# A change to a kernel

A Trainium2 kernel in Tile for eight cores. Each change is traced through the code before it is run; then its result is given, and at the end why.

## The inputs

From the reference program:

~~~python
kernel_name = 'mk_decoder_postln_d1_seqx_r8_5c6ec9'
~~~

The reference program's inputs, by name, type and shape, before any split over the cores:

~~~text
x: bfloat16 [16, 64, 256]
ctx_1024: bfloat16 [16, 64, 128]
L0_attn_Wq: bfloat16 [256, 256]
L0_attn_Wk: bfloat16 [256, 256]
L0_attn_Wv: bfloat16 [256, 256]
L0_attn_Wo: bfloat16 [256, 256]
L0_attn_Wbeta: bfloat16 [256, 16]
L0_attn_ln_w: bfloat16 [16, 16]
L0_attn_ln_b: bfloat16 [16, 16]
L0_attn_Wg1: bfloat16 [256, 16]
L0_attn_Wg2: bfloat16 [16, 256]
L0_attn_norm_w: bfloat16 [256]
L0_xattn_Wq: bfloat16 [256, 2048]
L0_xattn_Wk: bfloat16 [128, 2048]
L0_xattn_Wv: bfloat16 [128, 2048]
L0_xattn_Wo: bfloat16 [2048, 256]
L0_xattn_gq: bfloat16 [128]
L0_xattn_gk: bfloat16 [128]
L0_ffn_w_gate_up: bfloat16 [1408, 256]
L0_ffn_w_down: bfloat16 [256, 704]
~~~

## The kernel

This version passes the check below. Parts that the changes do not touch are left out, as marked.

~~~python
from contextlib import ExitStack, contextmanager
import numpy as np
import ml_dtypes
from concourse import mybir
import concourse.bass as bass
F32 = mybir.dt.float32
BF = mybir.dt.bfloat16
AF = mybir.ActivationFunctionType
OP = mybir.AluOpType
AX = mybir.AxisListType
ENG = mybir.EngineType
MAGIC = 12582912.0
# ... lines 13 to 20 left out
def bc(ap, shape):
    return ap.to_broadcast(shape)
def kernel(tc, ins, outs):
    nc = tc.nc
    V, S, G, T = nc.vector, nc.scalar, nc.gpsimd, nc.tensor
    out = outs[0]
    idx = np.arange(128)
    p16 = idx % 16
    same = (idx[:, None] // 16) == (idx[None, :] // 16)
    trim = np.ones((128, 64), np.float32)
    trim[:, 0:16] = p16[:, None] <= np.arange(16)[None, :]
    cen = (p16[:, None] == np.arange(16)[None, :]) - 1.0 / 16
    selg = np.zeros((128, 128), np.float32)
    selg[idx // 16, idx] = 1.0
    onec = np.zeros((128, 79), np.float32)
    onec[:, [15, 47]] = 1.0
    sel2 = (idx[:, None] % 32) == np.arange(16)[None, :]
    table = np.concatenate([np.eye(128), same, trim, cen, selg, onec, sel2], axis=1).astype(ml_dtypes.bfloat16)
    ctab = nc.inline_tensor(table, name="ctab")
    etab = nc.inline_tensor(np.eye(128).astype(np.float32), name="etab")
    with tc.tile_pool(name="w", bufs=1) as W, tc.tile_pool(name="ps", bufs=1, space=bass.MemoryType.PSUM) as P:
        def sb(shape, dt=F32, name=None):
            return W.tile(shape, dt, name=name)
        _n = [0]
        def ps(dt=F32, n=512, parts=128, tag="g"):
            _n[0] += 1
            return P.tile([parts, n], dt, name=f"{tag}{_n[0]}", tag=tag, bufs={"g": 4, "x": 2}[tag])
        kp = lambda nm: ins[nm][:, :].rearrange("(k p) n -> p k n", p=128)
        hb = lambda nm: ins[nm][:, :].rearrange("(h g) e -> (g e) h", h=2)
        x_sb = sb([128, 256], BF, "x_sb")
        nc.sync.dma_start(out=x_sb[:], in_=ins["x"][:, :, :].rearrange("b t f -> (b t) f"))
        ct = sb([128, 559], BF, "ct")
        nc.scalar.dma_start(out=ct[:], in_=ctab[:, :])
        ident, bdmask, trimask, cenm = ct[:, 0:128], ct[:, 128:256], ct[:, 256:320], ct[:, 320:336]
        selg, onec, sel2 = ct[0:8, 336:464], ct[:, 464:543], ct[0:64, 543:559]
        wk = sb([128, 2, 256], BF, "wk")
        nc.sync.dma_start(out=wk[:], in_=kp("L0_attn_Wk"))
        wbeta = sb([128, 2, 16], BF, "wbeta")
        nc.scalar.dma_start(out=wbeta[:], in_=kp("L0_attn_Wbeta"))
# ... lines 60 to 67 stand in the diff
        w2 = sb([32, 704], BF, "w2")
        nc.sync.dma_start(out=w2[:], in_=ins["L0_ffn_w_down"][:, :])
        wq = sb([128, 2, 256], BF, "wq")
# ... lines 71 to 76 stand in the diff
        nc.gpsimd.dma_start(out=wg2[:], in_=ins["L0_attn_Wg2"][:, :])
        ctx_sb = sb([128, 128], BF, "ctx_sb")
        nc.sync.dma_start(out=ctx_sb[:], in_=ins["ctx_1024"][:, :, :].rearrange("b t f -> (b t) f"))
        xwk = sb([128, 2048], BF, "xwk")
        nc.sync.dma_start(out=xwk[:], in_=ins["L0_xattn_Wk"][:, :])
        gq = sb([128, 1], BF, "gq")
        nc.gpsimd.dma_start(out=gq[:], in_=ins["L0_xattn_gq"][:].rearrange("(p o) -> p o", o=1))
        gk = sb([128, 1], BF, "gk")
        nc.gpsimd.dma_start(out=gk[:], in_=ins["L0_xattn_gk"][:].rearrange("(p o) -> p o", o=1))
        nw = sb([128, 2], BF, "nw")
        nc.gpsimd.dma_start(out=nw[:], in_=ins["L0_attn_norm_w"][:].rearrange("(j r) -> r j", j=2))
# ... lines 88 to 90 left out
        nc.sync.dma_start(out=xwv[:], in_=ins["L0_xattn_Wv"][:, :])
# ... lines 92 to 94 left out
        nc.sync.dma_start(out=xwo[:], in_=ins["L0_xattn_Wo"][:, :].rearrange("(h p) n -> p h n", p=128))
        eyef = sb([128, 128], F32, "eyef")
        nc.sync.dma_start(out=eyef[:], in_=etab[:, :])
        def const(val, nm, dt=F32):
            t = sb([128, 1], dt, nm)
            G.memset(t[:], val)
            return t
        eps6 = const(1e-6, "eps6")
        eps5 = const(1e-5, "eps5")
        ones = const(1.0, "ones", BF)
        nmag = const(-MAGIC, "nmag")
        nl128 = const(-float(np.log(128.0)), "nl128")
        ln2 = const(float(np.log(2.0)), "ln2")
        def rsqrt(outap, inap, scale, eps, tmp):
            S.activation(tmp, inap, AF.Ln, bias=eps, scale=scale)
            return S.activation(outap, tmp, AF.Exp, scale=-0.5)
        def sigmoid(outap, inap, clampt, bias=0.0):
            V.tensor_scalar(clampt, inap, -1.0, 40.0, OP.mult, OP.min)
            S.activation(clampt, clampt, AF.Exp)
            S.activation(clampt, clampt, AF.Ln, bias=1.0)
            return S.activation(outap, clampt, AF.Exp, scale=-1.0, bias=bias)
        H2 = lambda ap, fh: ap.rearrange("p (c f x) -> p c f x", c=4, f=2)[:, :, fh, :]
        C = lambda t, c: t[:, 64 * c:64 * c + 64]
        fe = lambda ap: ap.rearrange("p (f e) -> p f e", f=4)
        b16 = lambda ap: bc(ap.unsqueeze(2), [128, 4, 16])
        bd = lambda nm, cs: {c: sb([128, 4, 128], BF, f"{nm}{c}") for c in cs}
        t0b, keb, knb, vb = bd("t0b", range(4)), bd("keb", range(4)), bd("knb", (1, 2, 3)), bd("vb", range(4))
        v4 = [sb([128, 64], BF, f"v{c}") for c in range(4)]
        aq = [sb([128, 4, 4 - c, 16], BF, f"aq{c}") for c in range(4)]
        ch = {c: sb([128, 3, 64], F32, f"ch{c}") for c in (1, 2, 3)}
        akk = {(a, c): sb([128, 4, 128], BF, f"akk{a}{c}") for c in (1, 2, 3) for a in range(c)}
        M = {}
        def proj(p, off, lhs):
            for fh in range(2):
                for k in range(2):
                    T.matmul(H2(p[:, off:off + 256], fh), lhs(k, fh), xT[:, k, :], start=k == 0, stop=k == 1)
        def expand(eng, dst, src):
            return eng.tensor_tensor(out=dst[:].rearrange("p f (g d) -> p f g d", g=8),
                                     in0=bc(src.rearrange("p (f d) -> p f d", f=4).unsqueeze(2), [128, 4, 8, 16]),
# ... lines 134 to 156 stand in the diff
            pav = pa[:, 0:64 * n].rearrange("p (f x) -> p f x", f=4)
            for f in range(4):
                T.matmul(pav[:, f, :], keb[c][:, f, :], qTn[:].rearrange("p (c f t) -> p c f t", c=4, f=4)[:, c:4, f, :], start=True, stop=True)
            return lambda: V.tensor_tensor(out=aq[c][:].rearrange("p f c t -> p f (c t)"), in0=pav,
                                           in1=bc(trimask[:, 0:16 * n].unsqueeze(1), [128, 4, 16 * n]), op=OP.mult)
        def mm_o(c):
            for f in range(4):
                fs = slice(16 * f, 16 * f + 16)
                if c < 3:
# ... lines 166 to 175 stand in the diff
            V.tensor_reduce(out=s1[:], in_=fe(pb[:, 0, :]), op=OP.add, axis=AX.X)
            lt = sb([128, 4], F32, f"lt{c}")
            rR = sb([128, 2, 4], F32, f"rR{c}")
            S.activation(lt[:], s1[:], AF.Ln, bias=eps6[:], scale=1.0 / 16)
            S.activation(rR[:, 1, :], lt[:], AF.Exp, scale=-1.0)
            M["s", c] = S.activation(rR[:, 0, :], lt[:], AF.Exp, scale=-0.5)
            act()
            V.tensor_tensor(out=pb[:, 3, :], in0=pb[:, 0, :], in1=ch[c][:, 0, :], op=OP.mult)
            s3 = sb([128, 3, 4], F32, f"s3{c}")
            V.tensor_reduce(out=s3[:].rearrange("p k f -> p (k f)"), in_=pb[:, 1:4, :].rearrange("p k (f e) -> p (k f) e", f=4),
                            op=OP.add, axis=AX.X)
            V.scalar_tensor_tensor(out=fe(ch[c][:, 2, :]), in0=b16(s3[:, 0, :]), scalar=-1.0 / 16, in1=fe(pb[:, 1, :]), op0=OP.mult, op1=OP.add)
            hide()
            wt = sb([128, 2, 4], F32, f"wt{c}")
            wz = sb([128, 4], F32, f"wz{c}")
            pz = sb([128, 2, 64], F32, f"pz{c}")
            V.scalar_tensor_tensor(out=wt[:], in0=s3[:, 1:3, :], scalar=1.0 / 16, in1=rR[:], op0=OP.mult, op1=OP.mult)
            V.tensor_tensor(out=pz[:].rearrange("p k (f e) -> p k f e", f=4), in0=ch[c][:, 1:3, :].rearrange("p k (f e) -> p k f e", f=4),
                            in1=bc(rR[:].unsqueeze(3), [128, 2, 4, 16]), op=OP.mult)
# ... lines 195 to 201 stand in the diff
        tr = sb([128, 4, 256], F32, "tr")
        ogT = sb([128, 2, 2, 4, 16], BF, "ogT")
        def post(lo, hi):
            n = hi - lo
            cs = slice(64 * lo, 64 * hi)
            pQf = (pQ if lo == 0 else pQ3)[:, 0:n, :].rearrange("p c x -> p (c x)")
            ov = lambda t: t.rearrange("p (c f t) -> p c f t", c=n, f=4)
            S.activation(sqb[:, 0, cs], pQf, AF.Square)
            pr = ps()
            T.matmul(pr[:, 0:64 * n], bdmask, sqb[:, 0, cs], start=True, stop=True)
            yield
            V.tensor_tensor(out=og[:, cs], in0=pQf, in1=wsig[:, cs], op=OP.mult)
            yield
            rsqrt(tr[:, 1, cs], pr[:, 0:64 * n], 1.0 / 16, eps6[:], tr[:, 0, cs])
            yield
            V.tensor_tensor(out=og[:, cs], in0=og[:, cs], in1=tr[:, 1, cs], op=OP.mult)
            V.tensor_tensor(out=og[:, cs], in0=og[:, cs], in1=qbs[:, cs], op=OP.add)
            yield
            S.activation(sqb[:, 1, cs], og[:, cs], AF.Square)
            pr = ps()
            T.matmul(pr[:, 0:64 * n], bdmask, sqb[:, 1, cs], start=True, stop=True)
            yield
            rsqrt(tr[:, 3, cs], pr[:, 0:64 * n], 1.0 / 16, eps6[:], tr[:, 2, cs])
            yield
            V.tensor_tensor(out=ogT[:, :, :, lo:hi, :].rearrange("p f b c t -> p c (f b) t"), in0=ov(og[:, cs]), in1=ov(tr[:, 3, cs]), op=OP.mult)
            yield
        cT = sb([128, 128], BF, "cT")
        gqk = sb([128, 1], F32, "gqk")
        kTr = sb([128, 16, 128], BF, "kTr")
        xsq = sb([128, 16, 128], BF, "xsq")
        kTx = sb([128, 16, 128], BF, "kTx")
        vN = sb([128, 2, 8, 128], BF, "vN")
        hs = lambda t, g: t[:, 4 * g:4 * g + 4, :].rearrange("p h x -> p (h x)")
        def mm_k(g):
            pk = ps(tag="x")
            for i in range(4):
                h = 4 * g + i
# ... lines 239 to 245 stand in the diff
        def mm_kb(g):
            pk = ps(tag="x")
            for i in range(4):
                T.matmul(pk[:, 128 * i:128 * i + 128], bc(sel2[:, 4 * g + i:4 * g + i + 1], [64, 128]), xrh[:], start=True, stop=True)
# ... lines 250 to 256 stand in the diff
            return lambda: S.copy(vN[:, b, 4 * q:4 * q + 4, :].rearrange("p h d -> p (h d)"), pv[:])
        am1, am2 = sb([88, 2], F32, "am1"), sb([32, 1], F32, "am2")
        sc1, sc2 = sb([88, 2], F32, "sc1"), sb([32, 1], F32, "sc2")
        iv1, iv2 = sb([88, 2], F32, "iv1"), sb([32, 1], F32, "iv2")
        qq1, qq2 = sb([88, 2, 256], F32, "qq1"), sb([32, 704], F32, "qq2")
        w1q, w2q = sb([88, 2, 256], BF, "w1q"), sb([32, 704], BF, "w2q")
        pay = sb([128, 550], BF, "pay")
# ... lines 264 to 267 left out
        xc = sb([128, 256], F32, "xc")
        xst = sb([128, 6], F32, "xst")
        xmv = sb([128, 2], F32, "xmv")
        with tc.manual_schedule(engines={ENG.PE, ENG.Activation, ENG.DVE, ENG.Pool}):
            xT = sb([128, 2, 128], BF, "xT")
            pt = ps(BF, 1024)
            pt2 = ps(BF, 1024)
            for k, (p, cp) in enumerate(((pt, V.tensor_copy), (pt2, S.copy))):
                T.transpose(p[:, 0:128], x_sb[:, 128 * k:128 * k + 128], ident)
                cp(xT[:, k, :].rearrange("p (c b t) -> p b c t", c=4, b=2), p[:, 0:128].rearrange("p (b c t) -> p b c t", b=2, c=4))
            wbr = sb([128, 2, 256], BF, "wbr")
            V.tensor_copy(wbr[:].rearrange("p k (h e) -> p (k h) e", e=16), bc(wbeta[:].rearrange("p k h -> p (k h)").unsqueeze(2), [128, 32, 16]))
            pK, pV, pQB = ps(), ps(), ps()
            proj(pK, 0, lambda k, fh: wk[:, k, 128 * fh:128 * fh + 128])
            proj(pQB, 256, lambda k, fh: wbr[:, k, 128 * fh:128 * fh + 128])
            ksq = sb([128, 256], BF, "ksq")
            S.activation(ksq[:], pK[:, 0:256], AF.Square)
            V.tensor_reduce(out=am1[:], in_=w1[:], op=OP.max, axis=AX.X, apply_absolute_value=True)
            beta = sb([128, 256], F32, "beta")
            clamp(beta[:], pQB[:, 256:512])
            pks = ps(tag="x")
            T.matmul(pks[:, 0:256], bdmask, ksq[:], start=True, stop=True)
            pw2n = ps(tag="x")
            T.matmul(pw2n[:, 0:32], selg, lnn[:].rearrange("p h e -> p (h e)"), start=True, stop=True)
            proj(pQB, 0, lambda k, fh: wq[:, k, 128 * fh:128 * fh + 128])
            proj(pV, 0, lambda k, fh: wv[:, k, 128 * fh:128 * fh + 128])
            pg1 = ps(tag="x")
            for k in range(2):
                T.matmul(pg1[0:16, 0:128], wg1[:, k, :], xT[:, k, :], start=k == 0, stop=k == 1)
# ... lines 297 to 323 stand in the diff
            cenw = sb([128, 2, 2, 16], BF, "cenw")
            lbd = sb([128, 2, 128], BF, "lbd")
            for fh in range(2):
                G.tensor_scalar(cenf[:, fh, :], cenm, lnf[:, 0, fh:fh + 1], 0.0, OP.mult, OP.add)
# ... lines 328 to 482 stand in the diff
            tq = sb([128, 16], F32, "tq")
            rq = sb([128, 16], F32, "rq")
            def mm_xq(g):
                pq = ps()
                for i in range(4):
# ... lines 488 to 496 stand in the diff
            pT = sb([128, 8, 128], BF, "pT")
            oT = sb([128, 16, 128], BF, "oT")
            sm = sb([128, 16, 64], F32, "sm")
            ex = sb([128, 16, 64], F32, "ex")
            mx = sb([128, 16], F32, "mx")
            nb = sb([128, 16], F32, "nb")
            den = sb([128, 16], F32, "den")
# ... lines 504 to 506 left out
            def mm_s(g):
                psx[g] = ps()
                for i in range(4):
                    h = 4 * g + i
                    for b in range(2):
                        T.matmul(psx[g][64 * b:64 * b + 64, 64 * i:64 * i + 64], qTx[:, h, 64 * b:64 * b + 64], kTx[:, h, 64 * b:64 * b + 64], start=True, stop=True)
            sv = lambda g: psx[g][:, 0:256].rearrange("p (h x) -> p h x", h=4)
            def s_max(g):
                V.tensor_reduce(out=H4(mx, g), in_=sv(g), op=OP.max, axis=AX.X)
            def s_sub(g):
# ... lines 517 to 522 stand in the diff
            def s_prob(g, eng):
                V.reciprocal(H4(rden, g), H4(den, g))
                eng.tensor_tensor(out=H4(prob, g), in0=H4(ex, g), in1=bc(H4(rden, g).unsqueeze(2), [128, 4, 64]), op=OP.mult)
            def s_fused(h):
                S.activation(ex[:, h, :], psx[h // 4][:, 64 * (h % 4):64 * (h % 4) + 64], AF.Exp, scale=rq[:, h:h + 1], bias=nb[:, h:h + 1], accum_out=den[:, h:h + 1])
            def mm_p(g):
                pp = ps(BF, 1024, tag="x")
                for i in range(2):
                    T.transpose(pp[:, 128 * i:128 * i + 128], prob[:, 4 * g + 2 * i:4 * g + 2 * i + 2, :].rearrange("p h x -> p (h x)"), ident)
                S.copy(pT[:, 2 * g:2 * g + 2, :].rearrange("p h x -> p (h x)"), pp[:, 0:256])
            def mm_ov(g):
                po2 = [ps(tag="x"), ps(tag="x")]
                for i in range(4):
                    h = 4 * g + i
                    hp, par = h // 2, 64 * (h % 2)
# ... lines 538 to 567 stand in the diff
            G.tensor_tensor(out=wf[:], in0=xwo[:, :, 0:128], in1=xwo[:, :, 128:256], op=OP.add)
# ... lines 569 to 601 stand in the diff
                    T.transpose(pw[:, 176 * k + 88 * i:176 * k + 88 * i + 88], w1q[:, i, 128 * k:128 * k + 128], ident[0:88, 0:88])
            pw2 = ps(BF, 1024)
# ... lines 604 to 636 stand in the diff
            V.tensor_copy(mu2[:], pO[:, 256:257])
            V.scalar_tensor_tensor(out=y2[:], in0=pO[:, 0:256], scalar=mu2[:], in1=x1[:], op0=OP.subtract, op1=OP.add)
        def sumsq_ln(y, nm):
            junk = sb([128, 256], BF, nm + "j")
            s = sb([128, 1], F32, nm + "s")
            S.activation(junk[:], y, AF.Square, accum_out=s[:])
            l = sb([128, 1], F32, nm + "l")
            S.activation(l[:], s[:], AF.Ln, bias=eps5[:], scale=1.0 / 256)
            rr = sb([128, 1], F32, nm + "r")
            S.activation(rr[:], l[:], AF.Exp, scale=-0.5)
            return l, rr
        with tc.collective(replica_groups=[list(range(8))], shared_outs=[wall[:]], sems=1) as cc:
            (recv,) = cc.sems
            cc.remote_dma_broadcast_einops(wall[:], pay[:], remote_sem=recv, repeat="R p f -> S p R f")
            cc.wait_inc(recv, 16, acquire=[wall[:]])
        wms = sb([128, 6], F32, "wms")
        V.tensor_reduce(out=wms[:], in_=wall[:, :, 544:550].rearrange("p r i -> p i r"), op=OP.add, axis=AX.X)
# ... lines 654 to 657 left out
        V.tensor_reduce(out=ax[:], in_=y2[:], op=OP.max, axis=AX.X, apply_absolute_value=True)
# ... lines 659 to 661 left out
        V.reciprocal(ia[:], axc[:])
        ix = sb([128, 1], F32, "ix")
        V.scalar_tensor_tensor(out=ix[:], in0=r2[:], scalar=1e8, in1=ia[:], op0=OP.mult, op1=OP.min)
        xr = sb([128, 256], F32, "xr")
        V.tensor_scalar(xr[:], y2[:], ix[:], MAGIC, OP.mult, OP.add)
        sx = sb([128, 1], F32, "sx")
        V.tensor_tensor(out=sx[:], in0=axc[:], in1=r2[:], op=OP.mult)
        V.tensor_scalar(sx[:], sx[:], 1e-8, None, OP.max)
        x2 = sb([128, 256], F32, "x2")
        G.tensor_scalar(x2[:], y2[:], r2[:], 0.0, OP.mult, OP.add)
        px = ps()
        for k in range(2):
            T.transpose(px[:, 128 * k:128 * k + 128], xr[:, 128 * k:128 * k + 128], eyef[:])
        xqT = sb([128, 2, 128], BF, "xqT")
        V.tensor_scalar(xqT[:].rearrange("p k x -> p (k x)"), px[:, 0:256], MAGIC, None, OP.subtract)
        gp, up = [], []
        for t in range(2):
            for lst, base in ((gp, 0), (up, 4)):
                p = ps()
                for k in range(2):
                    T.matmul(p[:, 0:352], xqT[:, k, :], wall[:, base + 2 * t:base + 2 * t + 2, 176 * k:176 * k + 176], start=k == 0, stop=k == 1)
# ... lines 683 to 686 left out
        for t in range(2):
            sl = slice(352 * t, 352 * t + 352)
            sil = S.activation(ee[:, sl], gp[t][:, 0:352], AF.Silu, scale=sx[:])
            V.tensor_tensor(out=hh[:, sl], in0=ee[:, sl], in1=up[t][:, 0:352], op=OP.mult)
            V.tensor_reduce(out=ah2[:, t:t + 1], in_=hh[:, sl], op=OP.max, axis=AX.X, apply_absolute_value=True)
        with tc.issue_after(sil.ins):
            S.preload_act_table_set("natural_log_exp_and_others")
        ah = sb([128, 1], F32, "ah")
        V.tensor_tensor(out=ah[:], in0=ah2[:, 0:1], in1=ah2[:, 1:2], op=OP.max)
# ... lines 696 to 699 left out
        V.reciprocal(ih[:], sh[:])
        V.tensor_tensor(out=ih[:], in0=ih[:], in1=sx[:], op=OP.mult)
        hT = sb([128, 6, 128], BF, "hT")
        pd = ps()
        for t in range(2):
            n3 = 384 if t == 0 else 320
            V.tensor_scalar(hh[:, 384 * t:384 * t + n3], hh[:, 384 * t:384 * t + n3], ih[:], MAGIC, OP.mult, OP.add)
            ph = ps()
            for i in range(3):
                ii = 3 * t + i
                n = 128 if ii < 5 else 64
                T.transpose(ph[0:n, 128 * i:128 * i + 128], hh[:, 128 * ii:128 * ii + n], eyef[:])
            if t == 0:
                S.activation(hT[:, 0:3, :].rearrange("p k x -> p (k x)"), ph[:, 0:384], AF.Identity, bias=nmag[:])
            else:
                V.tensor_scalar(hT[:, 3:5, :].rearrange("p k x -> p (k x)"), ph[:, 0:256], MAGIC, None, OP.subtract)
                V.tensor_scalar(hT[0:64, 5, :], ph[0:64, 256:384], MAGIC, None, OP.subtract)
        for i in range(6):
            n = 128 if i < 5 else 64
            T.matmul(pd[:, 0:256], hT[0:n, i, :], wall[0:n, :, 352 + 32 * i:384 + 32 * i], start=i == 0, stop=i == 5, skip_group_check=True)
        for i in range(6):
            n = 128 if i < 5 else 64
            T.matmul(pd[:, 256:257], hT[0:n, i, :], wmb[0:n, i:i + 1], start=False, stop=i == 5, skip_group_check=True)
        y3 = sb([128, 256], F32, "y3")
        V.scalar_tensor_tensor(out=y3[:], in0=pd[:, 0:256], scalar=sh[:], in1=x2[:], op0=OP.mult, op1=OP.add)
        m3 = sb([128, 1], F32, "m3")
        nm3 = sb([128, 1], F32, "nm3")
        V.tensor_tensor(out=m3[:], in0=pd[:, 256:257], in1=sh[:], op=OP.mult)
# ... lines 728 to 730 left out
        S.activation(jk[:], y3[:], AF.Square, bias=nm3[:], accum_out=s3s[:])
        l3 = sb([128, 1], F32, "l3")
        r3 = sb([128, 1], F32, "r3")
        rsqrt(r3[:], s3s[:], 1.0 / 256, eps5[:], l3[:])
# ... lines 735 to 742 left out
~~~

## The check

Each version is built for the chip and then run in the instruction-level simulator with its race detector on. The run must end, and the outputs must be finite and agree with the reference within bounds. A version can fail by a data race, a semaphore race, a deadlock, NaN or inf, wrong values, a read of memory that it has not written, or a refusal by the build. The simulator fills memory that was never written with NaN and refuses most reads of bytes that still belong to an earlier tile. Tile gives a tile its slot at its first write; tiles of one tag take their slots in the order in which the code first writes them, while other ready work may be reordered; a deadlock over slots is found when the kernel is built. The race detector takes semaphore waits and drains, with what follows from them, as order. Queue order serves between TensorE's matmuls and transposes, except in the row-tile case below; on another engine it does not order a compute instruction's write after an earlier compute instruction's read, whatever the distance. It also counts as data races, when nothing orders them, two engines on one PSUM bank and 32-partition quadrant, reads included; two matmuls from different row tiles of one tiling mode into one bank and quadrant; and two Pool instructions in which different Q7 cores both read or both write the same 16 partitions, the cores being counted from each operand's start partition. A wait on an engine's compute instruction covers its earlier compute instructions. Most reads of SBUF or PSUM bytes last written under another tensor's name are refused, padding included.

## Change 1, to the kernel above

~~~diff
--- before.py
+++ after.py
@@ -60,8 +60,6 @@
         lnt = sb([128, 2, 2], BF, "lnt")
         nc.gpsimd.dma_start(out=lnt[:, 0, :], in_=hb("L0_attn_ln_w"))
         nc.gpsimd.dma_start(out=lnt[:, 1, :], in_=hb("L0_attn_ln_b"))
-        lnn = sb([8, 2, 16], BF, "lnn")
-        nc.scalar.dma_start(out=lnn[:], in_=ins["L0_attn_ln_w"][:, :].rearrange("(h g) e -> g h e", h=2))
         S.preload_act_table_set("natural_log_exp_and_others")
         w1 = sb([88, 2, 256], BF, "w1")
         nc.sync.dma_start(out=w1[:], in_=ins["L0_ffn_w_gate_up"][:, :].rearrange("(i p) n -> p i n", p=88))
@@ -71,6 +69,8 @@
         nc.sync.dma_start(out=wq[:], in_=kp("L0_attn_Wq"))
         wv = sb([128, 2, 256], BF, "wv")
         nc.sync.dma_start(out=wv[:], in_=kp("L0_attn_Wv"))
+        lnn = sb([8, 2, 16], BF, "lnn")
+        nc.gpsimd.dma_start(out=lnn[:], in_=ins["L0_attn_ln_w"][:, :].rearrange("(h g) e -> g h e", h=2))
         wg1 = sb([128, 2, 16], BF, "wg1")
         nc.gpsimd.dma_start(out=wg1[:], in_=kp("L0_attn_Wg1"))
         wg2 = sb([16, 256], BF, "wg2")
@@ -134,23 +134,30 @@
                                      in1=bc(bdmask.rearrange("p (g d) -> p g d", g=8).unsqueeze(1), [128, 4, 8, 16]), op=OP.mult)
         def clamp(outap, inap):
             V.tensor_scalar(outap, inap, -1.0, 40.0, OP.mult, OP.min)
-        def mm_c(c):
+        def mm_cb(c):
             p = P.tile([128, 64], F32, name="pC0", tag="kh", bufs=1) if c == 0 else ps()
             for f in range(4):
-                for n, (l, e) in enumerate(((t0b[c][:, f, :], 0), (t0b[c][:, f, :], 1), (lbd[:, f // 2, :], 0), (lbd[:, f // 2, :], 1))):
-                    T.matmul(p[:, 16 * f:16 * f + 16], l, cenw[:, f // 2, e, :], start=n == 0, stop=n == 3)
+                for e in range(2):
+                    T.matmul(p[:, 16 * f:16 * f + 16], lbd[:, f // 2, :], cenw[:, f // 2, e, :], start=f == 0 and e == 0, stop=False, skip_group_check=True)
+            return p
+        def mm_ct(c, p):
+            for f in range(4):
+                for e in range(2):
+                    T.matmul(p[:, 16 * f:16 * f + 16], t0b[c][:, f, :], cenw[:, f // 2, e, :], start=False, stop=e == 1, skip_group_check=True)
             return p
         def mm_a(c1, c):
             pa = ps()
             for f in range(4):
                 T.matmul(pa[:, 128 * f:128 * f + 128], keb[c1][:, f, :], knb[c][:, f, :], start=True, stop=True)
             return lambda: S.copy(akk[c1, c][:].rearrange("p f x -> p (f x)"), pa[:])
-        def mm_kh(c):
-            kh = P.tile([128, 64], F32, name=f"kh{c}", tag="kh", bufs=1)
-            M["kh", c] = kh
-            for f in range(4):
-                for c1 in range(c):
-                    M["t", c] = T.matmul(kh[:, 16 * f:16 * f + 16], akk[c1, c][:, f, :], v4[c1][:, 16 * f:16 * f + 16], start=c1 == 0, stop=c1 == c - 1)
+        def mm_kh(c, c1):
+            if c1 == 0:
+                M["kh", c] = (P.tile([128, 64], F32, name=f"kh{c}", tag="kh", bufs=1),
+                              ps() if c == 3 else P.tile([128, 64], F32, name=f"khd{c}", tag="q", bufs=1))
+            for p in M["kh", c]:
+                for f in range(4):
+                    T.matmul(p[:, 16 * f:16 * f + 16], akk[c1, c][:, f, :], v4[c1][:, 16 * f:16 * f + 16],
+                             start=c1 == 0 and f == 0, stop=c1 == c - 1, skip_group_check=True)
         def mm_q(c):
             n = 4 - c
             pa = ps()
@@ -166,10 +173,11 @@
                     T.matmul(pQ[:, c:3, fs], vb[c][:, f, :], aq[c][:, f, 0:3 - c, :], start=(c == 0 and f == 0), stop=True, skip_group_check=True)
                 T.matmul(pQ3[:, 0, fs], vb[c][:, f, :], aq[c][:, f, 3 - c, :], start=(c == 0 and f == 0), stop=True, skip_group_check=True)
         def chain(c, hide, act, pre=None):
-            kh = M["kh", c]
+            kha, kh = M["kh", c]
+            kh = kh[:, 0:64]
             pb = sb([128, 4, 64], F32, f"pb{c}")
-            S.activation(pb[:, 0, :], kh[:], AF.Square)
-            V.tensor_tensor(out=pb[:, 1:3, :], in0=bc(kh[:].unsqueeze(1), [128, 2, 64]), in1=ch[c][:, 0:2, :], op=OP.mult)
+            S.activation(pb[:, 0, :], kha[:], AF.Square)
+            V.tensor_tensor(out=pb[:, 1:3, :], in0=bc(kh.unsqueeze(1), [128, 2, 64]), in1=ch[c][:, 0:2, :], op=OP.mult)
             if pre:
                 pre()
             s1 = sb([128, 4], F32, f"s1{c}")
@@ -195,7 +203,7 @@
             V.tensor_tensor(out=wz[:], in0=wt[:, 0, :], in1=wt[:, 1, :], op=OP.add)
             V.tensor_tensor(out=pz[:, 0, :], in0=pz[:, 0, :], in1=pz[:, 1, :], op=OP.add)
             V.tensor_tensor(out=wz[:], in0=wz[:], in1=rR[:, 1, :], op=OP.mult)
-            V.tensor_tensor(out=fe(pz[:, 1, :]), in0=fe(kh[:]), in1=b16(wz[:]), op=OP.mult)
+            V.tensor_tensor(out=fe(pz[:, 1, :]), in0=fe(kh), in1=b16(wz[:]), op=OP.mult)
             M["v", c] = V.tensor_tensor(out=v4[c][:], in0=pz[:, 0, :], in1=pz[:, 1, :], op=OP.subtract)
         og = sb([128, 256], F32, "og")
         sqb = sb([128, 2, 256], BF, "sqb")
@@ -239,7 +247,7 @@
                 T.matmul(pk[:, 128 * i:128 * i + 128], xwk[:, 128 * h:128 * h + 128], cT[:], start=True, stop=True)
             return lambda: S.copy(hs(kTr, g), pk[:])
         def k_sq(g):
-            V.tensor_tensor(out=hs(xsq, g), in0=hs(kTr, g), in1=hs(kTr, g), op=OP.mult)
+            G.tensor_tensor(out=hs(xsq, g), in0=hs(kTr, g), in1=hs(kTr, g), op=OP.mult)
         def mm_ks(g):
             for h in range(4 * g, 4 * g + 4):
                 T.matmul(pks2[0:64, 0:128], onec[:, 15 - h:79 - h], xsq[:, h, :], start=h == 0, stop=h == 15)
@@ -250,7 +258,7 @@
             return lambda: V.scalar_tensor_tensor(out=hs(kTx, g), in0=hs(kTr, g), scalar=gqk[:], in1=pk[:], op0=OP.mult, op1=OP.mult)
         def mm_v(n):
             b, q = n // 2, n % 2
-            pv = ps(tag="x")
+            pv = ps()
             xv = xwv[:].rearrange("p (q h i d) -> p q i h d", q=2, h=4, i=2)
             for i in range(2):
                 T.matmul(pv[64 * i:64 * i + 64, :], cT[:, 64 * b:64 * b + 64], xv[:, q, i, :, :], start=True, stop=True)
@@ -297,27 +305,23 @@
             V.tensor_reduce(out=am2[:], in_=w2[:], op=OP.max, axis=AX.X, apply_absolute_value=True)
             ktl = sb([128, 256], F32, "ktl")
             rk = sb([128, 256], F32, "rk")
-            for c in (1, 2, 3):
-                S.activation(ch[c][:, 0, :].rearrange("p (h b e) -> p h b e", h=2, b=2),
-                             bc(pw2n[:, 0:32].rearrange("p (h e) -> p h e", h=2).unsqueeze(2), [128, 2, 2, 16]), AF.Square)
             S.activation(ktl[:], pks[:, 0:256], AF.Ln, bias=eps6[:])
             S.activation(beta[:], beta[:], AF.Exp)
             S.activation(rk[:], ktl[:], AF.Exp, scale=-0.5)
             S.activation(beta[:], beta[:], AF.Ln, bias=1.0)
             sq = sb([128, 256], F32, "sq")
-            clamp(sq[:], pQB[:, 0:256])
             g1T = sb([16, 128], BF, "g1T")
             S.copy(g1T[:], pg1[0:16, 0:128])
             S.activation(beta[:], beta[:], AF.Exp, scale=-1.0, bias=ln2[:])
-            S.activation(sq[:], sq[:], AF.Exp)
             pg = ps(tag="x")
             for fh in range(2):
                 T.matmul(H2(pg[:, 0:256], fh), wg2[:, 128 * fh:128 * fh + 128], g1T[:], start=True, stop=True)
+            for c in (1, 2, 3):
+                S.activation(ch[c][:, 0, :].rearrange("p (h b e) -> p h b e", h=2, b=2),
+                             bc(pw2n[:, 0:32].rearrange("p (h e) -> p h e", h=2).unsqueeze(2), [128, 2, 2, 16]), AF.Square)
             pc = ps(BF, 1024, tag="x")
             T.transpose(pc[:, 0:128], ctx_sb[:], ident)
-            S.activation(sq[:], sq[:], AF.Ln, bias=1.0)
             S.copy(cT[:], pc[:, 0:128])
-            S.activation(sq[:], sq[:], AF.Exp, scale=-1.0)
             lnf = sb([128, 2, 2], F32, "lnf")
             G.tensor_copy(lnf[:], lnt[:])
             cenf = sb([128, 2, 16], F32, "cenf")
@@ -328,155 +332,169 @@
                 G.tensor_scalar(lbd[:, fh, :], bdmask, lnf[:, 1, fh:fh + 1], 0.0, OP.mult, OP.add)
             G.tensor_copy(cenw[:, :, 0, :], cenf[:])
             G.tensor_tensor(out=cenw[:, :, 1, :], in0=cenf[:], in1=cenw[:, :, 0, :], op=OP.subtract)
+            kTn = sb([128, 256], BF, "kTn")
+            V.tensor_tensor(out=kTn[:], in0=pK[:, 0:256], in1=rk[:], op=OP.mult)
+            clamp(sq[:], pQB[:, 0:256])
+            expand(V, knb[1], C(kTn, 1))
+            expand(G, knb[2], C(kTn, 2))
             lbB = sb([128, 256], F32, "lbB")
             for fh in range(2):
                 G.tensor_copy(H2(lbB[:], fh), bc(lnf[:, 1, fh:fh + 1].unsqueeze(2), [128, 4, 32]))
-            kTn = sb([128, 256], BF, "kTn")
-            V.tensor_tensor(out=kTn[:], in0=pK[:, 0:256], in1=rk[:], op=OP.mult)
-            expand(V, knb[1], C(kTn, 1))
-            expand(G, knb[2], C(kTn, 2))
             kTe = sb([128, 256], BF, "kTe")
             V.scalar_tensor_tensor(out=kTe[:], in0=kTn[:], scalar=-1.0, in1=beta[:], op0=OP.mult, op1=OP.mult)
-            expand(V, keb[0], C(kTe, 0))
-            a01 = mm_a(0, 1)
-            a01()
             t0 = sb([128, 256], BF, "t0")
             V.tensor_tensor(out=t0[:], in0=kTn[:], in1=pV[:, 0:256], op=OP.subtract)
+            expand(V, keb[0], C(kTe, 0))
+            S.activation(sq[:], sq[:], AF.Exp)
+            S.activation(sq[:], sq[:], AF.Ln, bias=1.0)
+            k0 = mm_k(0)
+            pC0 = mm_cb(0)
+            a01 = mm_a(0, 1)
+            k0()
+            k_sq(0)
+            a01()
             expand(V, t0b[0], C(t0, 0))
             expand(G, t0b[2], C(t0, 2))
-            pQ = P.tile([128, 4, 64], F32, name="pQ", tag="q", bufs=1)
-            pC0 = mm_c(0)
+            mm_ct(0, pC0)
             expand(V, t0b[1], C(t0, 1))
             V.tensor_scalar(v4[0][:], pC0[:, 0:64], float(1e-6 ** -0.5), None, OP.mult)
-            mm_kh(1)
-            pC1 = mm_c(1)
+            pC1 = mm_ct(1, mm_cb(1))
             S.copy(ch[1][:, 1, :], pC1[:, 0:64])
+            mm_kh(1, 0)
+            S.activation(sq[:], sq[:], AF.Exp, scale=-1.0)
             expand(V, keb[1], C(kTe, 1))
             expand(G, keb[2], C(kTe, 2))
             expand(G, knb[3], C(kTn, 3))
-            a12, a02 = mm_a(1, 2), mm_a(0, 2)
-            k0 = mm_k(0)
+            a02, a12 = mm_a(0, 2), mm_a(1, 2)
             sig = sb([128, 256], F32, "sig")
             qTn = sb([128, 256], BF, "qTn")
+            pC2 = mm_cb(2)
             def act1():
                 a02()
                 a12()
-                pC2 = mm_c(2)
-                S.activation(sig[:], sig[:], AF.Exp)
+                mm_ct(2, pC2)
                 S.copy(ch[2][:, 1, :], pC2[:, 0:64])
-            def hide1():
-                V.tensor_tensor(out=qTn[:], in0=sq[:], in1=pQB[:, 0:256], op=OP.mult)
-            chain(1, hide1, act1, lambda: clamp(sig[:], pg[:, 0:256]))
-            k0()
+            chain(1, lambda: None, act1)
             expand(G, vb[0], v4[0][:])
             expand(G, t0b[3], C(t0, 3))
+            mm_kh(2, 0)
+            mm_kh(2, 1)
+            V.tensor_tensor(out=qTn[:], in0=sq[:], in1=pQB[:, 0:256], op=OP.mult)
+            clamp(sig[:], pg[:, 0:256])
+            k1 = mm_k(1)
             q0 = mm_q(0)
-            mm_kh(2)
-            q0()
-            q1 = mm_q(1)
             a03, a13, a23 = mm_a(0, 3), mm_a(1, 3), mm_a(2, 3)
-            k1 = mm_k(1)
+            pC3 = mm_cb(3)
             def act2():
                 a03()
                 a13()
                 a23()
-                pC3 = mm_c(3)
-                S.activation(sig[:], sig[:], AF.Ln, bias=1.0)
+                mm_ct(3, pC3)
                 S.copy(ch[3][:, 1, :], pC3[:, 0:64])
-                S.activation(sig[:], sig[:], AF.Exp, scale=-1.0)
-            chain(2, q1, act2)
+                S.activation(sig[:], sig[:], AF.Exp)
+            chain(2, lambda: None, act2)
+            k_sq(1)
             expand(G, vb[1], v4[1][:])
             expand(G, keb[3], C(kTe, 3))
-            mm_kh(3)
-            q2 = mm_q(2)
+            mm_kh(3, 0)
+            mm_kh(3, 1)
+            mm_kh(3, 2)
+            q0()
+            expand(V, vb[2], v4[2][:])
+            q1 = mm_q(1)
+            pQ = P.tile([128, 4, 64], F32, name="pQ", tag="q", bufs=1)
             pQ3 = ps()[:, 0:64].unsqueeze(1)
             wsig = sb([128, 256], F32, "wsig")
             qbs = sb([128, 256], F32, "qbs")
             G.tensor_tensor(out=qbs[:], in0=qTn[:], in1=lbB[:], op=OP.add)
+            g0 = post(0, 3)
+            def act3():
+                S.activation(sig[:], sig[:], AF.Ln, bias=1.0)
+                S.activation(sig[:], sig[:], AF.Exp, scale=-1.0)
+                k1()
+            chain(3, q1, act3)
+            k2 = mm_k(2)
+            q2 = mm_q(2)
             for fh in range(2):
                 G.tensor_scalar(H2(wsig[:], fh), H2(sig[:], fh), lnf[:, 0, fh:fh + 1], 0.0, OP.mult, OP.add)
             G.tensor_tensor(out=qbs[:], in0=qbs[:], in1=sig[:], op=OP.mult)
-            expand(V, vb[2], v4[2][:])
             q2()
-            q3 = mm_q(3)
             mm_o(0)
             mm_o(1)
             mm_o(2)
-            g0 = post(0, 3)
-            def act3():
-                k1()
-                next(g0)
-            chain(3, q3, act3)
             expand(V, vb[3], v4[3][:])
+            q3 = mm_q(3)
+            q3()
             mm_o(3)
             next(g0)
+            k2()
+            next(g0)
+            next(g0)
             g3 = post(3, 4)
-            next(g0)
-            k2 = mm_k(2)
-            k2()
-            next(g3)
-            next(g0)
-            V.tensor_scalar(sc1[:], am1[:], 1.0 / 127.0, 1e-8, OP.mult, OP.max)
-            V.tensor_scalar(sc2[:], am2[:], 1.0 / 127.0, 1e-8, OP.mult, OP.max)
-            V.reciprocal(iv1[:], sc1[:])
-            V.reciprocal(iv2[:], sc2[:])
             next(g3)
             next(g0)
             next(g3)
-            k_sq(0)
-            next(g0)
-            next(g3)
-            k3 = mm_k(3)
             next(g3)
             next(g0)
-            next(g3)
-            k3()
             G.tensor_copy(nwf[:], nw[:])
             for j in range(2):
                 G.tensor_scalar(wop[:, j, 0:256], woa[:, j, :], nwf[:, j:j + 1], 0.0, OP.mult, OP.add)
+            next(g3)
+            next(g3)
+            next(g0)
             V.tensor_reduce(out=wsum[:], in_=wop[:, :, 0:256], op=OP.add, axis=AX.X)
+            next(g3)
+            next(g0)
             V.tensor_scalar(wop[:, :, 256], wsum[:], 1.0 / 256, None, OP.mult)
             next(g3)
+            k3 = mm_k(3)
+            k3()
             py = ps()
             for j in range(2):
                 T.matmul(py[:, 0:257], ogT[:, j, :, :, :].rearrange("p b c t -> p (b c t)"), wop[:, j, :], start=j == 0, stop=j == 1)
-            for i in range(2):
-                G.tensor_scalar(qq1[:, i, :], w1[:, i, :], iv1[:, i:i + 1], MAGIC, OP.mult, OP.add)
-                G.tensor_scalar(w1q[:, i, :], qq1[:, i, :], MAGIC, sc1[:, i:i + 1], OP.subtract, OP.mult)
-            G.tensor_scalar(qq2[:], w2[:], iv2[:], MAGIC, OP.mult, OP.add)
-            G.tensor_scalar(w2q[:], qq2[:], MAGIC, sc2[:], OP.subtract, OP.mult)
-            G.memset(pay[64:128, 512:544], 0.0)
             V.bn_stats(out=xst[:], in_=x_sb[:])
-            k_sq(1)
+            k_sq(2)
+            k_sq(3)
+            G.tensor_tensor(out=gqk[:], in0=gq[:], in1=gk[:], op=OP.mult)
+            G.tensor_scalar(gqk[:], gqk[:], float(1.0 / np.sqrt(128.0)), 0.0, OP.mult, OP.add)
+            V.tensor_scalar(sc1[:], am1[:], 1.0 / 127.0, 1e-8, OP.mult, OP.max)
             V.bn_aggr(out=xmv[:], in_=xst[:])
+            V.tensor_scalar(sc2[:], am2[:], 1.0 / 127.0, 1e-8, OP.mult, OP.max)
             V.tensor_scalar(xc[:], x_sb[:], xmv[:, 0:1], None, OP.subtract)
+            pks2 = P.tile([64, 128], F32, name="pks2", tag="kh", bufs=1)
+            for g in range(3):
+                mm_ks(g)
             y1b = sb([128, 256], BF, "y1b")
             y1 = sb([128, 256], F32, "y1")
             mu1 = sb([128, 1], F32, "mu1")
+            vv0, vv1 = mm_v(0), mm_v(1)
+            vv0()
             V.tensor_copy(mu1[:], py[:, 256:257])
-            k_sq(2)
+            V.reciprocal(iv1[:], sc1[:])
+            V.reciprocal(iv2[:], sc2[:])
             V.scalar_tensor_tensor(out=y1b[:], in0=py[:, 0:256], scalar=mu1[:], in1=xc[:], op0=OP.subtract, op1=OP.add)
-            pks2 = P.tile([64, 128], F32, name="pks2", tag="kh", bufs=1)
-            for g in range(3):
-                mm_ks(g)
+            vv1()
+            mm_ks(3)
             x1T = sb([128, 2, 128], BF, "x1T")
             p1 = ps(BF, 1024)
             for k in range(2):
                 T.transpose(p1[:, 128 * k:128 * k + 128], y1b[:, 128 * k:128 * k + 128], ident)
-            S.copy(x1T[:].rearrange("p k x -> p (k x)"), p1[:, 0:256])
-            k_sq(3)
-            V.scalar_tensor_tensor(out=y1[:], in0=py[:, 0:256], scalar=mu1[:], in1=xc[:], op0=OP.subtract, op1=OP.add)
-            mm_ks(3)
             xtl = sb([64, 128], F32, "xtl")
             xrr = sb([64, 128], F32, "xrr")
             xrh = sb([64, 128], BF, "xrh")
             rsqrt(xrr[:], pks2[:], 1.0 / 128, eps5[0:64, :], xtl[:])
+            S.copy(x1T[:].rearrange("p k x -> p (k x)"), p1[:, 0:256])
+            V.scalar_tensor_tensor(out=y1[:], in0=py[:, 0:256], scalar=mu1[:], in1=xc[:], op0=OP.subtract, op1=OP.add)
             V.tensor_copy(xrh[:], xrr[:])
             V.tensor_tensor(out=xrh[32:64, :], in0=xrr[32:64, :], in1=xrh[32:64, :], op=OP.subtract)
             n1j, n1s, l1, r1 = sb([128, 256], BF, "n1j"), sb([128, 1], F32, "n1s"), sb([128, 1], F32, "l1"), sb([128, 1], F32, "r1")
             R1d, hl1, x1 = sb([128, 1], F32, "R1d"), sb([128, 1], F32, "hl1"), sb([128, 256], F32, "x1")
-            G.tensor_tensor(out=gqk[:], in0=gq[:], in1=gk[:], op=OP.mult)
-            G.tensor_scalar(gqk[:], gqk[:], float(1.0 / np.sqrt(128.0)), 0.0, OP.mult, OP.add)
+            for i in range(2):
+                G.tensor_scalar(qq1[:, i, :], w1[:, i, :], iv1[:, i:i + 1], MAGIC, OP.mult, OP.add)
+                G.tensor_scalar(w1q[:, i, :], qq1[:, i, :], -MAGIC, sc1[:, i:i + 1], OP.add, OP.mult)
+            G.tensor_scalar(qq2[:], w2[:], iv2[:], MAGIC, OP.mult, OP.add)
+            G.tensor_scalar(w2q[:], qq2[:], -MAGIC, sc2[:], OP.add, OP.mult)
+            G.memset(pay[64:128, 512:544], 0.0)
             qTx = sb([128, 16, 128], BF, "qTx")
             sqT = sb([128, 16, 128], BF, "sqT")
             pss = P.tile([128, 16], F32, name="pss", tag="q", bufs=1)
@@ -488,9 +506,10 @@
                     h = 4 * g + i
                     for k in range(2):
                         T.matmul(pq[:, 128 * i:128 * i + 128], xwq[:, k, 128 * h:128 * h + 128], x1T[:, k, :], start=k == 0, stop=k == 1)
-                S.copy(hs(qTx, g), pq[:])
+                return lambda: S.copy(hs(qTx, g), pq[:])
             def q_sq(g):
                 V.tensor_tensor(out=hs(sqT, g), in0=hs(qTx, g), in1=hs(qTx, g), op=OP.mult)
+            def mm_pss(g):
                 for h in range(4 * g, 4 * g + 4):
                     T.matmul(pss[:, h:h + 1], sqT[:, h, :], ones[:], start=True, stop=True)
             prob = sb([128, 16, 64], BF, "prob")
@@ -517,6 +536,7 @@
                 V.tensor_tensor(out=H4(sm, g), in0=sv(g), in1=bc(H4(mx, g).unsqueeze(2), [128, 4, 64]), op=OP.subtract)
             def s_mul(g, eng):
                 eng.tensor_tensor(out=H4(sm, g), in0=H4(sm, g), in1=bc(H4(rq, g).unsqueeze(2), [128, 4, 64]), op=OP.mult)
+            def s_exp(g):
                 S.activation(H4(ex, g), H4(sm, g), AF.Exp)
             def s_den(g):
                 V.tensor_reduce(out=H4(den, g), in_=H4(ex, g), op=OP.add, axis=AX.X)
@@ -538,30 +558,46 @@
                     for b in range(2):
                         T.matmul(po2[i % 2][:, 128 * (i // 2) + 64 * b:128 * (i // 2) + 64 * b + 64], vN[par:par + 64, b, hp, :],
                                  pT[par:par + 64, hp, 64 * b:64 * b + 64], start=True, stop=True)
-                for par, cp in enumerate((V.tensor_copy, S.copy)):
-                    cp(oT[:, 4 * g + par:4 * g + 4:2, :], po2[par][:, 0:256].rearrange("p (h x) -> p h x", h=2))
+                def evac():
+                    for par, cp in enumerate((V.tensor_copy, S.copy)):
+                        cp(oT[:, 4 * g + par:4 * g + 4:2, :], po2[par][:, 0:256].rearrange("p (h x) -> p h x", h=2))
+                return evac
             def mm_w(g):
                 for h in range(4 * g, 4 * g + 4):
                     T.matmul(pO[:, 0:256], oT[:, h, :], xwo[:, h, :], start=h == 0, stop=h == 15, skip_group_check=True)
                     T.matmul(pO[:, 256:257], oT[:, h, :], womb[:, h:h + 1], start=False, stop=h == 15, skip_group_check=True)
+            def rq_part(lo, hi):
+                S.activation(tq[:, lo:hi], pss[:, lo:hi], AF.Ln, bias=eps5[:], scale=R1d[:])
+                S.activation(rq[:, lo:hi], tq[:, lo:hi], AF.Exp, scale=-0.5, bias=hl1[:])
+            e0 = mm_xq(0)
             kb0, kb1 = mm_kb(0), mm_kb(1)
+            e1 = mm_xq(1)
             kb0()
+            S.activation(n1j[:], y1[:], AF.Square, accum_out=n1s[:])
+            e0()
             kb1()
-            mm_xq(0)
+            q_sq(0)
             kb2 = mm_kb(2)
-            q_sq(0)
+            e1()
+            mm_pss(0)
+            mm_s(0)
             kb2()
-            mm_xq(1)
+            q_sq(1)
+            e2 = mm_xq(2)
+            S.activation(l1[:], n1s[:], AF.Ln, bias=eps5[:], scale=1.0 / 256)
+            s_max(0)
             kb3 = mm_kb(3)
-            q_sq(1)
-            kb3()
-            S.activation(n1j[:], y1[:], AF.Square, accum_out=n1s[:])
-            mm_s(0)
-            mm_xq(2)
-            S.activation(l1[:], n1s[:], AF.Ln, bias=eps5[:], scale=1.0 / 256)
-            S.activation(r1[:], l1[:], AF.Exp, scale=-0.5)
+            mm_pss(1)
+            mm_s(1)
             S.activation(R1d[:], l1[:], AF.Exp, scale=-1.0, bias=nl128[:])
             S.activation(hl1[:], l1[:], AF.Copy, scale=-0.5)
+            e2()
+            s_sub(0)
+            rq_part(0, 8)
+            q_sq(2)
+            e3 = mm_xq(3)
+            s_max(1)
+            S.activation(r1[:], l1[:], AF.Exp, scale=-0.5)
             G.tensor_scalar(x1[:], y1[:], r1[:], 0.0, OP.mult, OP.add)
             womb = sb([128, 16], BF, "womb")
             wf = sb([128, 16, 128], F32, "wf")
@@ -569,33 +605,18 @@
             for n in (64, 32, 16, 8, 4, 2, 1):
                 G.tensor_tensor(out=wf[:, :, 0:n], in0=wf[:, :, 0:n], in1=wf[:, :, n:2 * n], op=OP.add)
             G.tensor_scalar(womb[:], wf[:, :, 0], 1.0 / 256, 0.0, OP.mult, OP.add)
-            s_max(0)
-            q_sq(2)
-            mm_xq(3)
-            vv0, vv1 = mm_v(0), mm_v(1)
-            mm_s(1)
-            s_max(1)
+            s_mul(0, V)
+            kb3()
+            mm_pss(2)
+            mm_s(2)
+            e3()
+            s_exp(0)
             q_sq(3)
-            mm_s(2)
+            s_sub(1)
+            s_max(2)
+            mm_pss(3)
             mm_s(3)
-            S.activation(tq[:], pss[:], AF.Ln, bias=eps5[:], scale=R1d[:])
-            S.activation(rq[:], tq[:], AF.Exp, scale=-0.5, bias=hl1[:])
-            s_sub(0)
-            s_sub(1)
-            vv0()
-            vv1()
-            s_mul(0, V)
             s_mul(1, V)
-            s_max(2)
-            s_max(3)
-            V.scalar_tensor_tensor(out=nb[:, 8:16], in0=mx[:, 8:16], scalar=-1.0, in1=rq[:, 8:16], op0=OP.mult, op1=OP.mult)
-            vv2, vv3 = mm_v(2), mm_v(3)
-            for h in (8, 9):
-                s_fused(h)
-            vv2()
-            vv3()
-            for h in (10, 11):
-                s_fused(h)
             pw = ps(BF, 1024)
             for k in range(2):
                 for i in range(2):
@@ -604,33 +625,49 @@
             for i in range(6):
                 n = 128 if i < 5 else 64
                 T.transpose(pw2[0:n, 32 * i:32 * i + 32], w2q[:, 128 * i:128 * i + n], ident[0:32, 0:32])
+            vv2 = mm_v(2)
+            rq_part(8, 16)
+            s_exp(1)
+            s_den(0)
+            vv2()
+            s_max(3)
+            V.scalar_tensor_tensor(out=nb[:, 8:16], in0=mx[:, 8:16], scalar=-1.0, in1=rq[:, 8:16], op0=OP.mult, op1=OP.mult)
+            vv3 = mm_v(3)
+            s_prob(0, V)
+            for h in (8, 9):
+                s_fused(h)
+            s_den(1)
+            mm_p(0)
+            s_prob(1, V)
+            vv3()
+            for h in (10, 11):
+                s_fused(h)
+            mm_p(1)
+            ov0 = mm_ov(0)
             V.tensor_copy(pay[:, 0:352], pw[:, 0:352])
             V.tensor_copy(pay[:, 352:512], pw2[:, 0:160])
             V.tensor_copy(pay[0:64, 512:544], pw2[0:64, 160:192])
             with nc.allow_low_precision(reason="column means of the quantised weights"):
                 V.tensor_reduce(out=pay[:, 544:550], in_=pay[:, 352:544].rearrange("p (i o) -> p i o", i=6), op=OP.add, axis=AX.X)
-            s_den(0)
-            s_prob(0, V)
-            mm_p(0)
-            s_den(1)
-            s_prob(1, V)
-            mm_p(1)
             s_prob(2, V)
             for h in (12, 13):
                 s_fused(h)
-            mm_ov(0)
+            mm_p(2)
+            ov0()
+            ov1 = mm_ov(1)
             for h in (14, 15):
                 s_fused(h)
+            ov1()
             pO = P.tile([128, 512], F32, name="pO", tag="q", bufs=1)
-            mm_p(2)
-            mm_ov(1)
+            mm_w(0)
+            ov2 = mm_ov(2)
             s_prob(3, V)
-            mm_w(0)
             mm_p(3)
-            mm_ov(2)
+            ov2()
             mm_w(1)
-            mm_ov(3)
             mm_w(2)
+            ov3 = mm_ov(3)
+            ov3()
             mm_w(3)
             y2 = sb([128, 256], F32, "y2")
             mu2 = sb([128, 1], F32, "mu2")
~~~

### Trace

1. Hunks in order.
- `lnn` moves below `wv`, and its DMA goes from `nc.scalar` to `nc.gpsimd`.
- `mm_c` splits into `mm_cb` (`lbd` terms, one start) and `mm_ct` (`t0b` terms). `mm_kh` takes `c1` and fills two tiles: tag `kh`, plus tag `q` (or `g` for c=3).
- `chain` reads `kha` on ACT and `kh` on DVE.
- `k_sq` moves from V to G.
- `mm_v` moves from tag `x` to `g`.
- The `ch[c][:, 0, :]` squares and the `sq` chain move later.
- The main body is reordered: `k0`..`k3`, `k_sq`, `q0`..`q3`, the places of `post`, `pQ`, the weight quantisation and `gqk`; `-MAGIC` with add replaces subtract.
- `mm_xq` and `mm_ov` return their evacuations. `q_sq` splits off `mm_pss`, `s_mul` splits off `s_exp`, and `rq_part` works on halves. The softmax and output order changes.

2. `lnn`: the DMA writes tile `lnn` before `T.matmul(pw2n[:, 0:32], selg, lnn[:]...)`. The name, shape [8,2,16] and BF dtype are unchanged, and a plain load is legal from GpSimd. Closed.

3. Does `mm_cb` lose a sum? `start=f == 0 and e == 0` clears the bits of the whole bank once. (f=0,e=0) overwrites and (0,1) adds. (1,0) finds clear bits and overwrites, and so on to (3,1). `mm_ct` then adds with start=False. The Trainium skill's PSUM page allows this: only the first matmul in the bank clears, and later column groups find clear bits and overwrite. Each tile has its own bank, so nothing clears it between the two calls. Closed.

4. `mm_kh(3, ·)`: at c1=0, f=0 starts and f=1..3 overwrite; c1=1 and 2 add. Both tiles get the same numbers. ACT reads `kha` and DVE reads the other bank, so the two engines do not share a bank. `akk[0,3]`, `akk[1,3]` and `akk[2,3]` come from `a03()`, `a13()`, `a23()` in `act2`, before these calls. `v4[2]` comes from `chain(2)`. Closed.

5. Tags `kh` and `q`, one slot each. `kh`: pC0, kh1, kh2, kh3, pks2; each is read before the next first write (pC0 by `v4[0]`, the others by the Square). `q`: khd1, khd2, pQ, pss, pO. khd1's last read is `fe(kh)` in `chain(1)`, before `mm_kh(2, 0)`; khd2's is in `chain(2)`, before `mm_o(0)`. Closed.

6. Tag `x`, two slots, early part. pks is freed by `ktl`, so pg1 enters. pg1 is freed by `g1T`, so pg enters. pw2n is freed by the moved squares, which do not need pg. pc then takes a slot and is freed by the `cT` copy. pk of `mm_k(0)` enters beside pg, which lives until `clamp(sig[:], pg[:, 0:256])`. `k1 = mm_k(1)` follows that clamp. No reader here waits on a later PE instruction.

7. Tag `g` near chain 2: `q0`'s tile, a03, a13 and a23 fill four slots, so `pC3 = mm_cb(3)` needs a fifth. Does that lock? `a03()` on ACT needs only chain 2's Square, Ln and Exps, whose PE inputs `mm_kh(2, 0/1)` were issued earlier. It frees a slot, and PE goes on. No cycle.

8. `k_sq` is now `G.tensor_tensor(out=hs(xsq, g), in0=hs(kTr, g), in1=hs(kTr, g), ...)`: SBUF operands, legal for GpSimd. Who writes `hs(kTr, g)` before each read? The only writer shown is the lambda that `mm_k` returns: `return lambda: S.copy(hs(kTr, g), pk[:])`.
- g=0: `k0()` precedes `k_sq(0)`. Good.
- g=1: `k1 = mm_k(1)` issues only the matmuls into PSUM. `act2` holds `a03()`, `a13()`, `a23()`, `mm_ct(3, pC3)`, the `ch[3]` copy and the Exp of `sig`, with no `k1()`. Right after `chain(2, lambda: None, act2)` stands `k_sq(1)`. The call `k1()` is in `act3`, run by the later `chain(3, q1, act3)`.
- g=2 and 3: `k2()` and `k3()` precede `k_sq(2)` and `k_sq(3)`. Good.

9. Could something else have filled `kTr[:, 4:8, :]`? `kTr = sb([128, 16, 128], BF, "kTr")` is a fresh tile of pool `W`. At `k_sq(1)` only group 0, `kTr[:, 0:4, :]`, has been written. Could the engines run `k1()` first anyway? Dependencies follow the order in which the code issues accesses, so the read by G comes first and the ACT copy is a write after a read, made to wait for it. Pool therefore reads 512 columns × 128 partitions that were never written, on every schedule. The old code had `k1()` in `act3` too, but its `k_sq(1)` came much later, after `py`. In this version the read was moved ahead and the write stayed.

10. Consequence: the bytes hold the simulator's NaN fill. `xsq[:, 4:8, :]` would be NaN, `mm_ks(1)` would put it into `pks2`, and from there it would reach `xrr` and `kTx`. The fault itself is a read of unwritten memory.

11. A slot deadlock at build would come earlier, so the late part is checked. At `vv2 = mm_v(2)` tag `g` holds psx[2], psx[3], pw and pw2. psx[2] is freed by `s_fused(8..11)`, which stand on ACT after `vv2()`, so that slot cannot serve. pw is freed by `V.tensor_copy(pay[:, 0:352], pw[:, 0:352])`. The DVE work before it (`s_den(0)`, `s_max(3)`, `nb`, `s_prob(0, V)`, `s_den(1)`, `s_prob(1, V)`) needs only ACT work placed before `vv2()` and PE work placed before `mm_v(2)`. pw therefore frees, and a slot taken from the free pool lets PE continue. It would lock only under strict rotation of slots, which would wait for psx[2].

12. Tag `x` late: `mm_p(2)` comes while both tiles of `ov0` await evacuation. po2[0] is freed by the DVE copy after `s_prob(2, V)`, independent of `mm_p(2)`; ACT then copies pp and po2[1]. `mm_p(3)` against `ov2` is alike. No cycle.

13. Remaining places. `vN` for `mm_ov(0)` needs n=0 and n=2, and `vv0()` and `vv2()` precede it. `rq_part(0, 8)` follows `mm_pss(0)`, `mm_pss(1)`, `R1d` and `hl1`. `gqk` is written before `kb0()`. `-MAGIC` with add equals the subtraction.

14. Weighing: the read in step 8 is certain on every schedule. The slot lock of step 11 is only possible, and not expected with a free pool. The forecast is a build that succeeds and a run that fails at `k_sq(1)`, reading group 1 of `kTr` before `k1()` writes it; NaN further on would be its effect.

Verdict before the run: it reads memory that it has not written, or goes out of bounds (chance of passing: 3 in 100).

### Result

The version read memory that it had not written, or went out of bounds.

~~~text
concourse.bass_interp.WorkerFailure: Worker process crashed during simulation: 1 (exit code 1), 2 (exit code 1), 3 (exit code 1), 4 (exit code 1), 5 (exit code 1), 6 (exit code 1), 7 (exit code 1), 8 (exit code 1)
Worker 1 raised RuntimeError: Attempt to read data for sbuf tensor kTr_196 (id: 72) accessed memory that's uninitialized
(The other workers' errors are in this exception's `raised`, and on stderr.)
~~~

## Trying a fix

Steps 8 and 9 found this fault. The message's `kTr_196` is the tile `kTr`, whose group 1 the early `k_sq(1)` reads while `k1()` still waits in `act3`. All 8 workers stop; the printed error is worker 1's. The read must follow `chain(3, q1, act3)`.

~~~diff
--- before.py
+++ after.py
@@ -394,5 +394,4 @@
                 S.activation(sig[:], sig[:], AF.Exp)
             chain(2, lambda: None, act2)
-            k_sq(1)
             expand(G, vb[1], v4[1][:])
             expand(G, keb[3], C(kTe, 3))
@@ -419,4 +418,5 @@
                 G.tensor_scalar(H2(wsig[:], fh), H2(sig[:], fh), lnf[:, 0, fh:fh + 1], 0.0, OP.mult, OP.add)
             G.tensor_tensor(out=qbs[:], in0=qbs[:], in1=sig[:], op=OP.mult)
+            k_sq(1)
             q2()
             mm_o(0)
~~~

`k_sq(1)` now stands after `chain(3, q1, act3)`, so `k1()` has written `kTr[:, 4:8, :]`, and it still precedes `mm_ks(1)`. It stays on Pool and no PSUM tile changes its order, so no slot lock is added. The Pool instructions behind it wait only on ACT work that needs nothing from them. The remaining risk is a fault that the early stop hid in the heavily reordered post, softmax and output parts; a recount of tags and writers finds none. Chance of passing: 86 in 100.

The patched version passed the check.

The pass confirms that the new order of `k1()` and `k_sq(1)` cures the fault; the patched version was not run on a chip. It gives up issuing the squaring of group 1 between chains 2 and 3. "The read must follow" is too strong: calling `k1()` before the early read would serve too. "Wait only on ACT work" is false: `G.tensor_scalar(qq1[:, i, :], ...)` further on waits for `iv1` from DVE. The code shows no other place to mend.

## Why change 1 failed

Tile takes dependencies from the order in which the code issues accesses, so a lambda's write counts where the lambda is called, not where `mm_k` returns it. Before the change, the place of `k_sq(1)` after `py` protected the read.

A chip would be harmed too: `xsq` group 1 would be squared from stale SBUF bytes and enter `pks2` through `mm_ks(1)`, giving wrong scales for at least those heads unless the bytes happened to be right. The failing version was not run on a chip.

The trace in hindsight. The forecast was right, and steps 8 and 9 decided it. The message confirms the tensor and the kind of fault, though not the group or the instruction; group 1 follows from the code.

Step 11 rested on a guess about how slots are handed out, "taken from the free pool". The simulation started, so the build found no slot deadlock in this version, which settles the doubts of steps 7, 11 and 12. Step 10's NaN further on was never reached. The patched version leaves the lines around `vv2` alone, and it built and ran to the end.

To carry over. When evacuations are returned as lambdas and their calls or consumers are moved, find the call of each lambda, not its creation, and check that it is issued before every reader that needs its data, group by group.
